# Packing the frequency rows of the spectral convolution to 57 complex values in DRAM and SBUF across all three stages

A Trainium2 kernel in raw Bass, reviewed for correctness before it was run.

## The reference

~~~python
import numpy as np
import jax
import jax.numpy as jnp
def _softmax(x, axis=-1):
    return jax.nn.softmax(x, axis=axis)
def _gelu(x):
    return jax.nn.gelu(x, approximate=True)
def _silu(x):
    return jax.nn.silu(x)
def _sigmoid(x):
    return jax.nn.sigmoid(x)
def _layernorm(x, axis=-1, eps=1e-5):
    m = jnp.mean(x, axis=axis, keepdims=True)
    v = jnp.var(x, axis=axis, keepdims=True)
    return (x - m) / jnp.sqrt(v + eps)
def _scatter_add(tgt, idx, src, axis=0):
    return tgt.at[idx].add(src)
def _segment_sum(src, seg, n):
    return jax.ops.segment_sum(src, seg, n)
kernel_name = 'mk_conv_preact_d4_conv_nchw64_3fa3f0'
def setup_inputs(seed: int = 0):
    np.random.seed(seed)
    _w = jnp.asarray
    def _rec_inputs():
        import jax
        import jax.numpy as jnp
        _gk = jax.random.key(seed)
        x = -8.268e-05 + 0.9999 * jax.random.normal(jax.random.fold_in(_gk, 1), (32, 64, 112, 112), jnp.float32)
        return x
    x = _rec_inputs()
    def _L0_conv_setup():
        import jax, jax.numpy as jnp
        import numpy as np
        key = jax.random.key(seed)
        k1, k2 = jax.random.split(key)
        x = jax.random.normal(k1, (64, 64, 112, 112), dtype=jnp.float32)
        weight = jax.random.normal(k2, (64, 64, 3, 3), dtype=jnp.float32) * 0.1
        alpha = jnp.ones((64, 1, 1), dtype=jnp.float32)
        return {'x': x, 'weight': weight, 'alpha': alpha}
    _L0_conv_all = _L0_conv_setup()
    _L0_conv_in = {k: v for k, v in _L0_conv_all.items() if k in ('weight', 'alpha', )}
    del _L0_conv_all
    def _L1_conv_setup():
        import jax, jax.numpy as jnp
        import numpy as np
        key = jax.random.key(seed)
        k1, k2 = jax.random.split(key)
        x = jax.random.normal(k1, (8, 64, 256, 512), dtype=jnp.float32)
        weight = jax.random.normal(k2, (64, 64, 64, 64, 2), dtype=jnp.float32) * 0.01
        return {'x': x, 'weight': weight}
    _L1_conv_all = _L1_conv_setup()
    _L1_conv_in = {k: v for k, v in _L1_conv_all.items() if k in ('weight', )}
    del _L1_conv_all
    def _L2_conv_setup():
        import jax, jax.numpy as jnp
        import numpy as np
        PADDING = (3, 3)
        STRIDE = (1, 1)
        key = jax.random.key(seed)
        k1, k2, k3 = jax.random.split(key, 3)
        B, Cin, H, W = (16, 64, 256, 256)
        Cout, kH, kW = (64, 7, 7)
        signal = jax.random.normal(k1, (B, Cin, H, W), dtype=jnp.float32)
        weight = jax.random.normal(k2, (Cout, Cin, kH, kW), dtype=jnp.float32) * 0.02
        bias = jax.random.normal(k3, (Cout,), dtype=jnp.float32) * 0.02
        return {'signal': signal, 'weight': weight, 'bias': bias}
    _L2_conv_all = _L2_conv_setup()
    _L2_conv_in = {k: v for k, v in _L2_conv_all.items() if k in ('weight', 'bias', )}
    del _L2_conv_all
    def _L3_conv_setup():
        import jax, jax.numpy as jnp
        import numpy as np
        WS = 8
        NH = 8
        DIM = 64
        HD = DIM // NH
        FF = 3
        KS = 5
        EPS = 1e-06
        def _norm(t):
            return jnp.sqrt(jnp.sum(t * t, axis=-1, keepdims=True))
        key = jax.random.key(seed)
        ks = jax.random.split(key, 9)
        B, C, H, W = (8, DIM, 256, 256)
        x = jax.random.normal(ks[0], (B, C, H, W), dtype=jnp.float32)
        qkv_w = jax.random.normal(ks[1], (3 * C, C), dtype=jnp.float32) * 0.02
        qkv_b = jax.random.normal(ks[2], (3 * C,), dtype=jnp.float32) * 0.02
        proj_w = jax.random.normal(ks[3], (C, C), dtype=jnp.float32) * 0.02
        proj_b = jax.random.normal(ks[4], (C,), dtype=jnp.float32) * 0.02
        scale = jax.random.normal(ks[5], (1, 1, C), dtype=jnp.float32) * 0.02
        pos_enc = jax.random.normal(ks[6], (1, WS * WS, C), dtype=jnp.float32) * 0.02
        dwc_w = jax.random.normal(ks[7], (HD, 1, KS, KS), dtype=jnp.float32) * 0.02
        dwc_b = jax.random.normal(ks[8], (HD,), dtype=jnp.float32) * 0.02
        return {'x': x, 'qkv_w': qkv_w, 'qkv_b': qkv_b, 'proj_w': proj_w, 'proj_b': proj_b, 'scale': scale, 'pos_enc': pos_enc, 'dwc_w': dwc_w, 'dwc_b': dwc_b}
    _L3_conv_all = _L3_conv_setup()
    _L3_conv_in = {k: v for k, v in _L3_conv_all.items() if k in ('qkv_w', 'qkv_b', 'proj_w', 'proj_b', 'scale', 'pos_enc', 'dwc_w', 'dwc_b', )}
    del _L3_conv_all
    return {
        "x": x,
        "L0_conv_weight": _L0_conv_in["weight"],
        "L0_conv_alpha": _L0_conv_in["alpha"],
        "L1_conv_weight": _L1_conv_in["weight"],
        "L2_conv_weight": _L2_conv_in["weight"],
        "L2_conv_bias": _L2_conv_in["bias"],
        "L3_conv_qkv_w": _L3_conv_in["qkv_w"],
        "L3_conv_qkv_b": _L3_conv_in["qkv_b"],
        "L3_conv_proj_w": _L3_conv_in["proj_w"],
        "L3_conv_proj_b": _L3_conv_in["proj_b"],
        "L3_conv_scale": _L3_conv_in["scale"],
        "L3_conv_pos_enc": _L3_conv_in["pos_enc"],
        "L3_conv_dwc_w": _L3_conv_in["dwc_w"],
        "L3_conv_dwc_b": _L3_conv_in["dwc_b"],
    }
def reference(x, L0_conv_weight, L0_conv_alpha, L1_conv_weight, L2_conv_weight, L2_conv_bias, L3_conv_qkv_w, L3_conv_qkv_b, L3_conv_proj_w, L3_conv_proj_b, L3_conv_scale, L3_conv_pos_enc, L3_conv_dwc_w, L3_conv_dwc_b):
    import jax
    import jax.numpy as jnp
    def _L0_conv_ref(x, weight, alpha):
        import jax, jax.numpy as jnp
        import numpy as np
        x_bin = jnp.sign(x)
        w_tern = jnp.round(jnp.tanh(weight))
        out = jax.lax.conv_general_dilated(x_bin, w_tern, window_strides=(1, 1), padding=((1, 1), (1, 1)), dimension_numbers=('NCHW', 'OIHW', 'NCHW'))
        return out * alpha
    def _L1_conv_ref(x, weight):
        import jax, jax.numpy as jnp
        import numpy as np
        B, C, H, W = x.shape
        O = weight.shape[1]
        x_ft = jnp.fft.rfft2(x, norm='ortho')
        full_w = x_ft.shape[-1]
        mlat = min(weight.shape[2], H // 2)
        mlon = min(weight.shape[3], full_w)
        xt = x_ft[:, :, :mlat, :mlon]
        w = jax.lax.complex(weight[:, :, :mlat, :mlon, 0], weight[:, :, :mlat, :mlon, 1])
        out_ft = jnp.einsum('bchw,cohw->bohw', xt, w)
        out_ft_full = jnp.zeros((B, O, H, full_w), dtype=out_ft.dtype)
        out_ft_full = out_ft_full.at[:, :, :mlat, :mlon].set(out_ft)
        return jnp.fft.irfft2(out_ft_full, s=(H, W), norm='ortho')
    def _L2_conv_ref(signal, weight, bias):
        import jax, jax.numpy as jnp
        import numpy as np
        PADDING = (3, 3)
        STRIDE = (1, 1)
        ph, pw = PADDING
        sh, sw = STRIDE
        kH, kW = (weight.shape[-2], weight.shape[-1])
        sig = jnp.pad(signal, ((0, 0), (0, 0), (ph, ph), (pw, pw)))
        Hp, Wp = (sig.shape[-2], sig.shape[-1])
        X = jnp.fft.rfftn(sig, axes=(-2, -1))
        K = jnp.fft.rfftn(weight, s=(Hp, Wp), axes=(-2, -1))
        Y = jnp.einsum('bchw,ochw->bohw', X, jnp.conj(K))
        y = jnp.fft.irfftn(Y, s=(Hp, Wp), axes=(-2, -1))
        out = y[..., :Hp - kH + 1:sh, :Wp - kW + 1:sw]
        out = out + bias[None, :, None, None]
        return out
    def _L3_conv_ref(x, qkv_w, qkv_b, proj_w, proj_b, scale, pos_enc, dwc_w, dwc_b):
        import jax, jax.numpy as jnp
        import numpy as np
        WS = 8
        NH = 8
        DIM = 64
        HD = DIM // NH
        FF = 3
        KS = 5
        EPS = 1e-06
        def _norm(t):
            return jnp.sqrt(jnp.sum(t * t, axis=-1, keepdims=True))
        B, C, H, W = x.shape
        xw = x.reshape(B, C, H // WS, WS, W // WS, WS)
        xw = xw.transpose(0, 2, 4, 3, 5, 1).reshape(-1, WS * WS, C)
        Bw, N, _ = xw.shape
        qkv = xw @ qkv_w.T + qkv_b
        q, k, v = jnp.split(qkv, 3, axis=-1)
        k = k + pos_enc
        q = jax.nn.relu(q) + EPS
        k = jax.nn.relu(k) + EPS
        sc = jax.nn.softplus(scale)
        q = q / sc
        k = k / sc
        qn, kn = (_norm(q), _norm(k))
        q = q ** FF
        k = k ** FF
        q = q / _norm(q) * qn
        k = k / _norm(k) * kn
        q = q.reshape(Bw, N, NH, HD).transpose(0, 2, 1, 3)
        k = k.reshape(Bw, N, NH, HD).transpose(0, 2, 1, 3)
        v = v.reshape(Bw, N, NH, HD).transpose(0, 2, 1, 3)
        kmean = k.mean(axis=2, keepdims=True)
        z = 1.0 / (jnp.einsum('bhnd,bhmd->bhnm', q, kmean) + EPS)
        s = N ** (-0.5)
        kv = jnp.einsum('bhnd,bhne->bhde', k * s, v * s)
        out = jnp.einsum('bhnd,bhde->bhne', q, kv) * z
        out = out.transpose(0, 2, 1, 3).reshape(Bw, N, C)
        vimg = v.reshape(Bw * NH, WS, WS, HD).transpose(0, 3, 1, 2)
        pad = KS // 2
        dwc = jax.lax.conv_general_dilated(vimg, dwc_w, window_strides=(1, 1), padding=[(pad, pad), (pad, pad)], feature_group_count=HD)
        dwc = dwc + dwc_b[None, :, None, None]
        dwc = dwc.reshape(Bw, C, N).transpose(0, 2, 1)
        out = out + dwc
        out = out @ proj_w.T + proj_b
        xr = out.reshape(B, H // WS, W // WS, WS, WS, C)
        xr = xr.transpose(0, 5, 1, 3, 2, 4).reshape(B, C, H, W)
        return xr
    def _gn(v, G=32, eps=1e-5):
        B_, C_, H_, W_ = v.shape
        g = v.reshape(B_, G, C_ // G, H_, W_)
        m = jnp.mean(g, axis=(2, 3, 4), keepdims=True)
        s = jnp.var(g, axis=(2, 3, 4), keepdims=True)
        return ((g - m) / jnp.sqrt(s + eps)).reshape(v.shape)
    def _ln_c(v, eps=1e-6):
        m = jnp.mean(v, axis=1, keepdims=True)
        s = jnp.var(v, axis=1, keepdims=True)
        return (v - m) / jnp.sqrt(s + eps)
    def _ln_t(v, eps=1e-5):
        m = jnp.mean(v, axis=-1, keepdims=True)
        s = jnp.var(v, axis=-1, keepdims=True)
        return (v - m) / jnp.sqrt(s + eps)
    def _to_tokens(v):
        B_, C_, H_, W_ = v.shape
        return v.reshape(B_, C_, H_ * W_).transpose(0, 2, 1)
    def _from_tokens(t, like):
        B_, C_, H_, W_ = like.shape
        return t.transpose(0, 2, 1).reshape(B_, C_, H_, W_)
    x = x + _L0_conv_ref(_gn(x), L0_conv_weight, L0_conv_alpha)
    x = x + _L1_conv_ref(_gn(x), L1_conv_weight)
    x = x + _L2_conv_ref(_gn(x), L2_conv_weight, L2_conv_bias)
    x = x + _L3_conv_ref(_gn(x), L3_conv_qkv_w, L3_conv_qkv_b, L3_conv_proj_w, L3_conv_proj_b, L3_conv_scale, L3_conv_pos_enc, L3_conv_dwc_w, L3_conv_dwc_b)
    return x
_drawn_inputs = setup_inputs
def setup_inputs(seed=0):
    import zlib
    import numpy as np
    out = dict(_drawn_inputs(seed))
    spreads = {'L0_conv_alpha': (1.0, 0.2)}
    factors = {'L2_conv_bias': 4.422,
     'L3_conv_qkv_w': 8.0,
     'L3_conv_qkv_b': 8.0,
     'L3_conv_proj_w': 8.0,
     'L3_conv_proj_b': 4.39,
     'L3_conv_scale': 8.0,
     'L3_conv_pos_enc': 8.0,
     'L3_conv_dwc_w': 8.0,
     'L3_conv_dwc_b': 8.0}
    for name, (base, spread) in spreads.items():
        noise = np.random.default_rng([zlib.crc32(name.encode()), seed]).standard_normal(out[name].shape)
        drawn = base * np.exp(spread * noise) if base else spread * noise
        out[name] = jnp.asarray(drawn.astype(out[name].dtype))
    for name, factor in factors.items():
        out[name] = (out[name] * factor).astype(out[name].dtype)
    return out
~~~

## The kernel before

This version passed the check below.

Parts that the change does not touch are left out, as marked.

~~~python
from contextlib import ExitStack
import numpy as np
import concourse.bass as bass
from concourse import mybir
ALU = mybir.AluOpType
ACT = mybir.ActivationFunctionType
AX = mybir.AxisListType
F32 = mybir.dt.float32
F16 = mybir.dt.float16
BF16 = mybir.dt.bfloat16
P = 128
C = 64
WS = 8
HEADS = 72
H = W = 112
J = H // 2
PIX = J * W
KH = H // 2
KW = W // 2 + 1
KP = KH // 2
FR = 2 * KW
FP = 128
ROWS = 4
CHUNKS = J // ROWS
N4 = ROWS * W
BANK = 512
GN_EPS = 1e-5
def above_zero(count):
    return not isinstance(count, int) or count > 0
class Count:
    def __init__(self):
        self.value = 0
    def next(self):
        self.value += 1
        return self.value
def constants():
    k, w = np.arange(KH), np.arange(KW)
    n = np.arange(H)
    ang = 2 * np.pi * np.outer(n, k) / H
    kh = k.reshape(KP // 2, 2, 2).transpose(0, 2, 1).reshape(-1)
    fwd_h = (np.stack([np.cos(ang), -np.sin(ang)], -1)[:, kh].reshape(H, 2 * KH) / H).reshape(J, 2, -1).transpose(1, 0, 2)
    fwd_h = fwd_h.reshape(H, -1)
    aw = 2 * np.pi * np.outer(n, w) / W
    fwd_w = np.concatenate([
        np.stack([np.cos(aw), -np.sin(aw)], -1).reshape(W, FR),
        np.stack([np.sin(aw), np.cos(aw)], -1).reshape(W, FR)], 1)
    inv_h = np.zeros((P, 2, H))
    inv_h[0:KH, 0], inv_h[64:64 + KH, 0] = np.cos(ang).T, -np.sin(ang).T
    inv_h[0:KH, 1], inv_h[64:64 + KH, 1] = np.sin(ang).T, np.cos(ang).T
    inv_w = np.zeros((P, W))
    twice = np.where((w == 0) | (w == W // 2), 1.0, 2.0)[:, None] / W
    inv_w[0:KW], inv_w[64:64 + KW] = np.cos(aw).T * twice, -np.sin(aw).T * twice
    p = np.arange(P)
    group = ((p[:, None] % C) // 2 == (p[None, :] % C) // 2) / 4.0
    head = (p[:, None] % C) // WS == np.arange(HEADS)[None, :] % WS
    tok = np.arange(P)
    win, y, x = tok // 64, tok % 64 // 8, tok % 8
    taps = np.zeros((P, 25, P))
    for t in range(25):
        ok = ((win[:, None] == win[None, :]) & (y[:, None] == y[None, :] + t // 5 - 2)
              & (x[:, None] == x[None, :] + t % 5 - 2))
        taps[:, t] = ok
    made = dict(fwd_h=fwd_h, fwd_w=fwd_w, inv_h=inv_h.reshape(P, 2 * H), inv_w=inv_w, group=group,
                head=head, ident=np.eye(P), taps=taps.reshape(P, 25 * P))
    return {k: np.ascontiguousarray(v, np.float32) for k, v in made.items()}
def pairs(eng, images, step):
    if images > 2:
        step(0)
    if images > 4:
        with eng.Fori(1, images // 2 - 1) as t:
            step(t)
def staged(eng, images, prep, step):
    def full(t):
        for odd in range(2):
            step(2 * t + odd, odd, True, True, True)
    prep(0, 0)
    step(-2, 0, True, True, False)
# ... lines 78 to 87 left out
X_PARTS = (4, 5, 6, 7, 8)
MEAN_AT = 10
SIGNS_AT = (10, 11, 12, 13)
VARIANCE_AT = 1
CENTER_AT = 12
FREQ_PARTS = ((0, 4), (4, 7))
def local_conv_and_forward_dft(nc, B, x, weight, alpha, cst, x1, xf):
    with ExitStack() as ctx:
        sb = lambda name, shape, dt=F32: ctx.enter_context(nc.sbuf_tensor("a_" + name, shape, dt))
        sem = lambda name: ctx.enter_context(nc.semaphore("a_" + name))
        ps = ctx.enter_context(nc.psum_tensor("a_ps", [P, 8, BANK], F32))
# ... lines 99 to 101 left out
        xh = sb("xh", [P, 2, C, W])
        yw = sb("yw", [P, 2, KH, C])
        freq = sb("freq", [P, KP, FP])
        wraw = sb("wraw", [C, C, 9])
        wpos = x1s[0:C].rearrange("p j w -> p (j w)")[:, 0:9 * C].rearrange("p (c t) -> p c t", t=9)
# ... lines 107 to 109 left out
        group = sb("group", [P, P])
        fh = sb("fh", [H, 2 * KH])
        fw = sb("fw", [W, 2, FR])
        alph = sb("alph", [P, 1])
        bnx = sb("bnx", [P, CHUNKS, 6])
# ... lines 115 to 146 left out
        GROUPS = C // 4 + KP // 4
# ... lines 148 to 150 left out
        def _(sp):
            for dst, src in ((wraw[:], weight.rearrange("o c h w -> o c (h w)")), (ident[:], cst["ident"]),
                             (group[:], cst["group"]), (fh[:], cst["fwd_h"]),
                             (fw[:], cst["fwd_w"].rearrange("h (r f) -> h r f", r=2)),
                             (alph[0:C], alpha), (alph[C:P], alpha)):
                sp.dma_start(dst, src).then_inc(cst_in, 16)
            def load(n, odd, half):
                src = x[bass.ds(n, 1)].rearrange("b c (s j) w -> s (b c) j w", s=2)[half]
                sp.dma_start(xc[C * half:C * half + C, odd], src).then_inc(x_in[odd], 16)
            def turn(n, odd):
                for half in range(2):
# ... lines 162 to 166 left out
                for hp in range(2):
                    src = x1[bass.ds(n, 1)].rearrange("b hp c j w -> hp (b j) c w")[hp]
                    sp.dma_start(xh[J * hp:J * hp + J, odd], src).then_inc(xh_in[odd], 16)
            for n in range(2):
                for half in range(2):
# ... lines 172 to 216 left out
        def _(dve):
            EDGE = 0.5493061443340549
# ... lines 219 to 310 left out
        def _(act):
# ... lines 312 to 328 left out
            def take(n, g):
# ... lines 330 to 338 left out
                for part, (lo, hi) in enumerate(FREQ_PARTS):
                    if g == lo and above_zero(16 * n):
                        act.wait_ge(freq_out[part], 16 * n)
                act.activation(freq[:, 4 * g:4 * g + 4, 0:FR],
                               ps[:, 4 + (C // 4 + g) % 3, 0:4 * FR].rearrange("p (k f) -> p k f", k=4), ACT.Copy,
                               scale=rstd[:]).then_inc(dft_copied, 1)
            def step(n, odd, conv, prep, rest):
# ... lines 346 to 359 left out
        def _(pe):
# ... lines 361 to 369 left out
                    pe.wait_ge(neg_mean, n)
                pe.matmul(ps[:, 3, 0:2], group[:], stx[:, odd], start=True, stop=True,
                          skip_group_check=True).then_inc(x_mean, 1)
            def conv_part(n, odd, c):
                pe.wait_ge(signed, 4 * n + (2 if ROWS * (c + 1) < J // 2 else 4))
                if above_zero(n * CHUNKS + max(c - 2, 0)):
                    pe.wait_ge(x1_done, n * CHUNKS + max(c - 2, 0))
                for t in range(6):
                    pr, kx = divmod(t, 3)
                    ins = pe.matmul(ps[:, c % 3, 0:N4], wst[:, pr, kx].rearrange("p q o -> p (q o)"),
                                    signs[:, odd, ROWS * c + pr:ROWS * c + pr + ROWS, kx:kx + W],
                                    start=(t == 0), stop=(t == 5))
                ins.then_inc(conv_done, 1)
            def spread(n, odd):
                pe.wait_ge(x1_stats, n + 1)
                if above_zero(n):
                    pe.wait_ge(x1_var, n)
                pe.matmul(ps[:, 7, 0:2], group[:], sty[:, odd], start=True, stop=True,
                          skip_group_check=True).then_inc(x1_group, 1)
            def dft(n, odd, g):
                if g == 0:
                    pe.wait_ge(xh_in[odd], 16 * (n + (2 - odd)))
                if g < C // 4:
                    if above_zero(n * GROUPS + max(g - 2, 0)):
                        pe.wait_ge(dft_copied, n * GROUPS + max(g - 2, 0))
                    for c in range(4):
                        ins = pe.matmul(ps[0:W, 4 + g % 3, H * c:H * c + H], xh[0:H, odd, 4 * g + c], fh[:],
                                        start=(c == 0), stop=(c == 3), skip_group_check=True)
                else:
                    pe.wait_ge(dft_copied, n * GROUPS + (g if g == C // 4 else g - 2))
                    k0 = 4 * (g - C // 4)
                    for k in range(k0, k0 + 4):
                        for r in range(2):
                            ins = pe.matmul(ps[:, 4 + g % 3, FR * (k % 4):FR * (k % 4) + FR],
                                            yw[0:W, r, 2 * k:2 * k + 2].rearrange("w k c -> w (k c)"), fw[:, r],
                                            start=(k % 4 == 0 and r == 0), stop=(k % 4 == 3 and r == 1),
                                            skip_group_check=True)
                ins.then_inc(dft_done, 1)
            def step(n, odd, conv, prep_next, rest):
                for c in range(CHUNKS):
                    if conv:
                        conv_part(n + 2, odd, c)
                    if rest and c == 0:
                        spread(n, odd)
                    if rest:
                        for g in group_at(c):
                            dft(n, odd, g)
                    if prep_next and c == MEAN_AT:
                        prep(n + 3, 1 - odd)
            staged(pe, B, prep, step)
def mix_frequencies(nc, B, weight, xf, yf):
    with ExitStack() as ctx:
        sb = lambda name, shape, dt=F32: ctx.enter_context(nc.sbuf_tensor("b_" + name, shape, dt))
        sem = lambda name: ctx.enter_context(nc.semaphore("b_" + name))
        ps = ctx.enter_context(nc.psum_tensor("b_ps", [P, 8, BANK], F32))
        wt = sb("wt", [P, 2, C, 2, FP // 2, 2])
        xs = sb("xs", [P, B, FP // 2, 2])
        xt = sb("xt", [P, 2, KW, 3, B])
        ys = sb("ys", [P, C, FP // 2])
        w_loaded = [sem("w_loaded0"), sem("w_loaded1")]
        x_loaded = sem("x_loaded")
        turned = sem("turned")
        mixed = [sem("mixed_low"), sem("mixed_high")]
        copied = [sem("copied_low"), sem("copied_high")]
        stored = sem("stored")
        padded = sem("padded")
        PER = BANK // C
        GROUPS = -(-KW // PER)
        block = ctx.enter_context(nc.Block())
        @block.sync
        def _(sp):
            def load_w(m, odd):
                for half in range(2):
                    if above_zero((m - 1) * 2 * GROUPS):
                        sp.wait_ge(mixed[half], (m - 1) * 2 * GROUPS)
                        sp.nop(nofuse=True)
                src = weight.rearrange("c o (m two u) w r -> two m c o u w r", two=2, u=2)
                for half in range(2):
                    sp.dma_start(wt[C * half:C * half + C, odd].rearrange("p o u w r -> p o (u w r)"),
                                 src[half, bass.ds(m, 1)].rearrange("m c o u w r -> (m c) o (u w r)")
                                 ).then_inc(w_loaded[odd], 16)
            def load_x(k):
                if above_zero(k):
                    sp.wait_ge(turned, k)
                    sp.nop(nofuse=True)
                sp.dma_start(xs[:], xf[bass.ds(k, 1)].rearrange("k p b f -> (k p) (b f)")).then_inc(x_loaded, 16)
            load_w(0, 0)
            load_x(0)
            load_w(1, 1)
            for k in range(1, 4):
                load_x(k)
            with sp.Fori(0, KP // 4 - 1) as t:
                for odd in range(2):
                    load_w(2 * t + (2 + odd), odd)
                    for u in range(2):
                        load_x(4 * t + (4 + 2 * odd + u))
        @block.gpsimd
        def _(pool):
            pool.memset(ys[:], 0.0).then_inc(padded, 1)
            def store(m, u):
                k = 2 * m + u
                for half in range(2):
                    pool.wait_ge(copied[half], (k + 1) * GROUPS)
                    pool.nop(nofuse=True)
                for half in range(2):
                    for r in range(2):
                        rows = slice(C * half + B * r, C * half + B * r + B)
                        there = yf[:, r, bass.ds(4 * m + (2 * half + u), 1)]
                        pool.dma_start(there.rearrange("b k o w -> (b k) (o w)"), ys[rows].rearrange("p o w -> p (o w)")
                                       ).then_inc(stored, 16)
            store(0, 0)
# ... lines 481 to 485 left out
        def take(eng, copy, half, between):
            def body(k, odd):
                if above_zero(64 * k):
                    eng.wait_ge(stored, 64 * k)
                for g in range(GROUPS):
                    lo, hi = g * PER, min(g * PER + PER, KW)
                    eng.wait_ge(mixed[half], k * GROUPS + (g + 1))
                    rows = slice(C * half, C * half + 2 * B)
                    copy(ys[rows, :, lo:hi].rearrange("p o w -> p w o"),
                         ps[rows, 4 * half + g % 4, 0:C * (hi - lo)].rearrange("p (w o) -> p w o", o=C)
                         ).then_inc(copied[half], 1)
# ... lines 497 to 510 left out
        def _(dve):
            def turn(k, odd):
                dve.wait_ge(x_loaded, 16 * (k + 1))
                for half in range(2):
                    if above_zero((k - 1) * GROUPS):
                        dve.wait_ge(mixed[half], (k - 1) * GROUPS)
                by_freq = xs[:, :, 0:KW].rearrange("p b w r -> p r w b")
                dve.tensor_scalar(xt[:, odd, :, 0], by_freq[:, 1], -1.0, None, ALU.mult)
                dve.tensor_copy(xt[:, odd, :, 1], by_freq[:, 0])
# ... lines 520 to 524 left out
        def _(pe):
            def body(m, odd, u):
# ... lines 527 to 529 left out
                for g in range(GROUPS):
                    lo, hi = g * PER, min(g * PER + PER, KW)
                    for half in range(2):
                        if above_zero(k * GROUPS + (g - 3)):
                            pe.wait_ge(copied[half], k * GROUPS + (g - 3))
                            pe.nop(nofuse=True)
                    for f in range(lo, hi):
                        at = C * (f - lo)
                        for r in range(2):
                            for half in range(2):
                                rows = slice(C * half, C * half + C)
                                ins = pe.matmul(ps[C * half:C * half + 2 * B, 4 * half + g % 4, at:at + C],
                                                xt[rows, u, f, 1 - r:3 - r].rearrange("p r b -> p (r b)"),
                                                wt[rows, odd, :, u, f, r], start=(f == lo and r == 0),
                                                stop=(f == hi - 1 and r == 1), skip_group_check=True)
                                if f == hi - 1 and r == 1:
# ... lines 546 to 553 left out
TOK = WS * WS
A7 = H // (2 * WS)
Q7 = W // (2 * WS)
QTOK = Q7 * 2 * TOK
QW = W // 4
PW = QW + 2
CROWS = 8
RING = 24
NQ = CROWS * QW
PRODUCTS = (("o", 0, 2), ("o", 2, 2), ("o", 1, 2), ("a", 1, 2), ("a", 0, 2), ("a", 2, 2), ("c", 1, 2), ("c", 0, 2),
            ("c", 2, 1))
CONV_BANKS = (0, 1, 6, 7)
GROUPS = 5
PLANE = {"c": 0, "o": 3, "a": 6}
E_AT, X0_AT, X2_AT, SLOTS = 9, 7, 13, 14
HALVES = 3
FIRST_TAP = [sum(taps for _, _, taps in PRODUCTS[:p]) for p in range(len(PRODUCTS))]
TAPS = sum(taps for _, _, taps in PRODUCTS)
CONV_MMS = TAPS * 4 * 3
NP = len(PRODUCTS)
ORDER = [(p, i) for p in range(NP) for i in range(12 * PRODUCTS[p][2])]
FIRST_ORDER = sorted(ORDER, key=lambda o: o[0] < NP - 1 and o[1] >= 3 * PRODUCTS[o[0]][2] or 2 * (o[0] == NP - 1))
NB, NT = HALVES, NP - HALVES
EARLY = 4
COPIED = (1, 4, 7, 10)
HALF_ROWS = ((slice(0, C), slice(C, P), 2), (slice(C, P), slice(0, C), 1))
NCH = 15
EPS = 1e-6
SPREAD_DVE = 5
def prepare_weights(nc, args, cst, to):
    with ExitStack() as ctx:
        sb = lambda name, shape, dt=F32: ctx.enter_context(nc.sbuf_tensor("w_" + name, shape, dt))
        sem = lambda name: ctx.enter_context(nc.semaphore("w_" + name))
        ps = ctx.enter_context(nc.psum_tensor("w_ps", [P, 8, BANK], F32))
# ... lines 588 to 615 left out
        LOADS = [
            (to["ident"][:], cst["ident"]), (to["group"][:], cst["group"]), (to["head"][:], cst["head"]),
            (to["inv_h"][:], cst["inv_h"].rearrange("p (r h) -> p r h", r=2)), (to["inv_w"][:], cst["inv_w"]),
            (taps[:], cst["taps"].rearrange("p (t q) -> p t q", t=25)),
            (conv_w[0:C], args["L2_conv_weight"].rearrange("o c h w -> o c (h w)")),
# ... lines 621 to 635 left out
        def _(sp):
            for dst, src in LOADS:
                if len(src.shape) == 1:
                    src = src.rearrange("(c i) -> c i", i=1)
                sp.dma_start(dst, src).then_inc(loaded, 16)
        @block.gpsimd
        def _(pool):
# ... lines 643 to 741 left out
            ins.then_inc(put, 1)
            for ky in range(7):
                dve.wait_ge(high_put, ky + 1)
                for q in range(2):
                    ins = dve.tensor_tensor(place(1, ky, q), turned_taps(ky), place(0, ky, q), ALU.subtract)
                ins.then_inc(split, 1)
            for t in range(25):
                for d in range(SPREAD_DVE):
                    if t == 0:
                        ins = dve.tensor_scalar(to["spread"][:, d], taps[:, t], stencil[:, d, t:t + 1], None, ALU.mult)
                    else:
                        ins = dve.scalar_tensor_tensor(to["spread"][:, d], taps[:, t], stencil[:, d, t:t + 1],
                                                       to["spread"][:, d], ALU.mult, ALU.add)
                ins.then_inc(dve_at, 1)
                dve.wait_ge(dve_at, done.next())
            dve.wait_ge(bias_sum, 1)
            dve.tensor_tensor(to["pbias"][:], ps[:, 7, 0:1], pb[:], ALU.add)
PIECES = (14, 26, 38, 52, 72, 112, 188)
FIRST_PIECES = (0, 40, 0, 64, 0, 150, 188)
STAT_BANK = (4, 2)
def image_steps(eng, images, bring, both, last):
    def step(t):
        for odd in range(2):
            bring(2 * t + (1 + odd), 1 - odd)
            both(2 * t + (1 + odd), 1 - odd, True)
    bring(0, 0)
    both(0, 0, False)
    pairs(eng, images, step)
    bring(images - 1, 1)
    both(images - 1, 1, True)
    last(images, 0)
def large_conv_and_attention(nc, B, args, cst, x1, yf, out):
    with ExitStack() as keep:
        sb = lambda name, shape, dt=F32: keep.enter_context(nc.sbuf_tensor("c_" + name, shape, dt))
        ident = sb("ident", [P, P])
        group = sb("group", [P, P])
        head = sb("head", [P, HEADS])
        inv_h = sb("inv_h", [P, 2, H])
        inv_w = sb("inv_w", [P, W])
        wst = sb("wst", [P, 2, 4, TAPS, 2, C], F16)
        unscale = sb("unscale", [P, 1])
        cbias = sb("cbias", [P, 1])
        wqkv = sb("wqkv", [P, 3, C])
        wproj = sb("wproj", [P, C])
        bqk = sb("bqk", [P, 2, C])
        bv = sb("bv", [P, C])
        epsc = sb("epsc", [P, C])
        spread = sb("spread", [P, WS, P])
        pbias = sb("pbias", [P, 1])
        prepare_weights(nc, args, cst, dict(
            ident=ident, group=group, head=head, inv_h=inv_h, inv_w=inv_w, wst=wst, unscale=unscale,
            cbias=cbias, wqkv=wqkv, wproj=wproj, bqk=bqk, bv=bv, epsc=epsc, spread=spread, pbias=pbias))
        sem = lambda name: keep.enter_context(nc.semaphore("c_" + name))
        ps = keep.enter_context(nc.psum_tensor("c_ps", [P, 8, BANK], F32))
        xr = sb("xr", [P, 2, J, W])
        ys = sb("ys", [P, C, FP // 2])
        xp_all = sb("xp", [P, 2 * 9 * (RING + 3) * PW], F16)
        xp = xp_all[:].rearrange("p (s k j w) -> p s k j w", s=2, k=9, j=RING + 3)
        z = xp_all[:, 0:2 * H * C].bitcast(F32).rearrange("p (h c) -> p h c", h=H)
        tn = sb("tn", [P, 2, SLOTS, ROWS, PW])
        bs = sb("bs", [P, 3, NQ])
        sm = sb("sm", [P, 2, NQ])
        bn2 = sb("bn2", [P, CHUNKS, 6])
        bn3 = sb("bn3", [P, CHUNKS, 6])
        mv = sb("mv", [P, 2])
        st = sb("st", [P, 2])
        gst = sb("gst", [P, 4])
        nrm = sb("nrm", [P, 2, 2])
        xn = sb("xn", [P, 2 * Q7, TOK])
        qk = sb("qk", [P, 2, Q7, 2, C])
        v = sb("v", [P, WS + 1, 2 * Q7, WS])
        sq = sb("sq", [P, 2, Q7, 2, C])
        cube = sb("cube", [P, Q7, 2, 2, C])
        s2 = sb("s2", [P, 2 * Q7, 2])
        s6 = sb("s6", [P, 2 * Q7, 2])
        fac = sb("fac", [P, 2 * Q7, 2])
        qt = sb("qt", [P, QTOK])
        kvm = sb("kvm", [P, 2, Q7, HEADS])
        inv = sb("inv", [P, 2, Q7, WS])
        att = qt[:].rearrange("p (q r d h) -> p q r d h", q=Q7, r=2, d=WS)
        att_t = att.rearrange("p q r d h -> p (q r) (d h)")
        dw = sq[:].rearrange("p r q k c -> p (r q k c)")[:, 0:QTOK].rearrange("p (d w h) -> p d w h", d=WS, h=WS)
        o2 = kvm[:].rearrange("p w q x -> p (w q x)")[:, 0:8 * W].rearrange("p (j x) -> p j x", j=8)
        x1_in = [sem("x1_in0"), sem("x1_in1")]
        x1_end = [sem("x1_end0"), sem("x1_end1")]
        out_done = [sem("out_done0"), sem("out_done1")]
        names = """ys_in zeros c1_done c1_taken c2_done differed padded x2_done bn_at stats_done grouped var_done std_done
            rstd_done normed normed_low hi_done lo_done prod_done b_taken t_taken added x3_done xn_done qkv_done qk_taken
            u_done u2_done s2_done q3_done k3_done u6_done s6_done ratio_at ratio_done f_done scaled dwc_done qt_done qt_taken
            kv_done kvm_done num_done den_done inv_done ones x2_stats mul_done att_done turned_back back_taken
            proj_done o2_done xo_done dw_taken bn3_done x2_copied x2_put""".split()
        s = type("Semaphores", (), {n: sem(n) for n in names})
        block = keep.enter_context(nc.Block())
        spans = [(ROWS * k, min(ROWS * (k + 1), J + 3)) for k in range(NCH)]
        def ring(k):
            lo, hi = spans[k]
            at = lo % RING
            places = [(at, hi - lo)]
            if lo and at == 0:
                places.append((RING, 3))
            return places
        def pad_put(k):
            return tn[:, k % 2, PLANE["o"] + 1:SLOTS:X0_AT - PLANE["o"] - 1, :, 1:1 + QW]
        def pad_get(odd):
            return xr[:, odd].rearrange("p j (i r) -> p r j i", r=4)
        def x2_copy(i):
            return kvm[:].rearrange("p w q x -> p (w q x)")[:, N4 * (i % 2):N4 * (i % 2) + N4]
        def sums(c, p, n=1):
            return ps[:, CONV_BANKS[(GROUPS * c + p // 2) % 4], NQ * (p % 2):NQ * (p % 2) + NQ * n]
        def phases(xr, odd, c):
            return xr[:, odd, CROWS * c:CROWS * c + CROWS].rearrange("p j (i r) -> p r j i", r=4)
        @block.sync
        def _(sp):
            def load_ys(n):
                if above_zero(16 * n):
                    sp.wait_ge(s.c1_done, 16 * n)
                    sp.nop(nofuse=True)
                for r in range(2):
                    src = yf[bass.ds(n, 1), r].rearrange("b k o w -> (b k) o w")
                    sp.dma_start(ys[64 * r:64 * r + KH], src).then_inc(s.ys_in, 16)
            def load_x1(n, odd, a):
                sp.dma_start(xr[:, odd, 8 * a:8 * a + 8],
                             x1[bass.ds(n, 1)].rearrange("b hp c j w -> (b hp c) j w")[:, 8 * a:8 * a + 8]
                             ).then_inc((x1_in if a < A7 - 1 else x1_end)[odd], 16)
            def load_next(t, odd, a):
                p = (odd + a) % 2
                sp.wait_ge(out_done[p], (A7 * t + ((A7 * odd + a - p) // 2 + 1)) * 32)
                sp.nop(nofuse=True)
                load_x1(2 * t + (2 + odd), odd, a)
            def store(t, odd, more):
                n = 2 * t + odd
                for a in range(A7):
                    sp.wait_ge(s.xo_done, n * A7 + (a + 1))
                    sp.nop(nofuse=True)
                    for hp in range(2):
                        dst = out[bass.ds(n, 1), :, 16 * a:16 * a + 16].rearrange(
                            "b c (j hp) w -> hp (b c) j w", hp=2)[hp]
                        sp.dma_start(dst, xr[C * hp:C * hp + C, odd, 8 * a:8 * a + 8]).then_inc(out_done[(odd + a) % 2], 16)
                    if more and a:
                        load_next(t, odd, a - 1)
                if more:
                    load_next(t, odd, A7 - 1)
            sp.wait_ge(s.zeros, 1)
            load_ys(0)
            for a in range(A7):
                load_x1(0, 0, a)
            load_ys(1)
            for a in range(A7):
                load_x1(1, 1, a)
            def step(t):
                for odd in range(2):
                    load_ys(2 * t + (2 + odd))
                    store(t, odd, True)
            pairs(sp, B, step)
            store(B // 2 - 1, 0, False)
            store(B // 2 - 1, 1, False)
            for p in range(2):
                sp.wait_ge(out_done[p], B // 2 * (A7 * 32))
        @block.tensor
        def _(pe):
            at = [0]
            pe.wait_ge(s.ones, 1)
            def conv_some(n, upto):
                while at[0] < upto:
                    c, i = divmod(at[0], CONV_MMS)
                    p, i = FIRST_ORDER[i] if c == 0 else ORDER[i]
                    kind, f, taps = PRODUCTS[p]
                    t, part = divmod(i, 3)
                    pr, k = divmod(t, taps)
                    chunk = n * A7 + c
                    if i == 0:
                        if p == 0:
                            pe.wait_ge(s.lo_done, n * NCH + (2 if c == 0 else min(2 * c + 3, NCH)))
                        if p == 8:
                            pe.wait_ge(s.b_taken, NB * chunk + 2)
                        elif c and p == 0:
                            pe.wait_ge(s.t_taken, NT * (chunk - 1) + 1)
                        elif c and p % 2 == 0:
                            pe.wait_ge(s.t_taken, NT * (chunk - 1) + min(p + 1, NT))
                        elif p == 0 and above_zero(n):
                            pe.wait_ge(s.t_taken, NT * chunk)
                    elif c == 0 and p == 0 and i == 3 * taps:
                        pe.wait_ge(s.lo_done, n * NCH + 3)
                    ws, xs = ((0, 0), (0, 1), (1, 0))[part]
                    row = CROWS * c % RING + pr
                    col = k + (kind == "o")
                    ins = pe.matmul(sums(c, p), wst[:, ws, pr, FIRST_TAP[p] + k].rearrange("p q o -> p (q o)"),
                                    xp[:, xs, PLANE[kind] + f, row:row + CROWS, col:col + QW],
                                    start=(i == 0 and p % 2 == 0), stop=(i == 12 * taps - 1), skip_group_check=True)
                    if i == 12 * taps - 1:
                        ins.then_inc(s.prod_done, 1)
                    at[0] += 1
            def stats(count, which):
                pe.wait_ge(s.stats_done, count + 1)
                if above_zero(count):
                    pe.wait_ge(s.rstd_done, count)
                pe.matmul(ps[:, STAT_BANK[which], 0:2], group[:], st[:], start=True, stop=True).then_inc(s.grouped, 1)
            def bring(n, odd):
                row = (n - 1) * A7
                if above_zero(row):
                    numerator(row - 1)
                pe.wait_ge(s.ys_in, 32 * (n + 1))
                if above_zero(n):
                    pe.wait_ge(s.t_taken, n * (A7 * NT))
                for g in range(16):
                    if above_zero(row):
                        if g == 8:
                            turn_back(row - 1)
                        if g == 12:
                            give_back(row - 1)
                    if g >= 4:
                        pe.wait_ge(s.c1_taken, n * 16 + (g - 3))
                        pe.nop(nofuse=True)
                    for o in range(4 * g, 4 * g + 4):
                        for r in range(2):
                            ins = pe.matmul(ps[64 * r:64 * r + 64, CONV_BANKS[g % 4], H * (o % 4):H * (o % 4) + H],
                                            ys[0:120, o], inv_h[0:120, r],
                                            start=(o % 4 == 0), stop=(o % 4 == 3), skip_group_check=True)
                    ins.then_inc(s.c1_done, 1)
                if above_zero(n):
                    if above_zero(row):
                        pe.wait_ge(s.qt_taken, row)
                    stats(2 * n - 1, 1)
                pe.wait_ge(s.c1_taken, n * 16 + 16)
                for g in range(CHUNKS):
                    if g >= 4:
                        taken = [c for c in range(g - 3) if c not in COPIED]
                        pe.wait_ge(s.x2_done, n * (CHUNKS - len(COPIED)) + len(taken))
                        copied = g - 3 - len(taken)
                        if copied:
                            pe.wait_ge(s.x2_copied, n * len(COPIED) + copied)
                    for j in range(4 * g, 4 * g + 4):
                        ins = pe.matmul(ps[:, CONV_BANKS[g % 4], W * (j % 4):W * (j % 4) + W],
                                        z[:, 2 * j:2 * j + 2].rearrange("p h c -> p (h c)"), inv_w[:],
                                        start=(j % 4 == 0), stop=(j % 4 == 3), skip_group_check=True)
                    ins.then_inc(s.c2_done, 1)
                if above_zero(n):
                    project(row, 0)
                    if above_zero(row):
                        pe.wait_ge(s.o2_done, row)
                stats(2 * n, 0)
                if above_zero(n):
                    project(row, 1)
            def project(l, g):
                if g == 0:
                    pe.wait_ge(s.xn_done, l + 1)
                    if above_zero(l):
                        pe.wait_ge(s.qt_taken, l)
                else:
                    pe.wait_ge(s.qk_taken, 4 * l + g)
                for q in range(2 * g, min(2 * g + 2, Q7)):
                    for r in range(2):
                        rows = slice(C * r, C * r + C)
                        ins = pe.matmul(ps[:, 2 + r, 3 * C * (q % 2):3 * C * (q % 2) + 3 * C],
                                        xn[rows, 2 * q:2 * q + 2].rearrange("p w t -> p (w t)"),
                                        wqkv[rows].rearrange("p k c -> p (k c)"),
                                        start=(q % 2 == 0), stop=(q % 2 == 1 or q == Q7 - 1), skip_group_check=True)
                ins.then_inc(s.qkv_done, 1)
            def numerator(l):
                pe.wait_ge(s.kvm_done, 2 * l + 2)
                pe.nop(nofuse=True)
                for q in range(Q7):
                    for w in range(2):
                        for r in range(2):
                            rows = slice(C * r, C * r + C)
                            ins = pe.matmul(ps[TOK * w:TOK * w + TOK, 4 + r, HEADS * q:HEADS * q + HEADS],
                                            qt[rows, P * q + TOK * w:P * q + TOK * w + TOK], kvm[rows, w, q],
                                            start=(q == 0), stop=(q == Q7 - 1), skip_group_check=True)
                ins.then_inc(s.num_done, 1)
            def turn_back(l):
                pe.wait_ge(s.att_done, l + 1)
                for q in range(Q7):
# ... lines 1014 to 1517 left out
        def _(pool):
            pool.memset(tn[:], 0.0)
            pool.memset(ys[:], 0.0).then_inc(s.zeros, 1)
            pool.memset(v[:, WS], 1.0).then_inc(s.ones, 1)
            def bring(n, odd):
# ... lines 1523 to 1604 left out
def build(nc, a, cst, x1, xf, yf, out):
    B = a["x"].shape[0]
# ... lines 1607 to 1610 left out
def kernel(**inputs):
# ... lines 1612 to 1618 left out
    for name, a in inputs.items():
        arrays[f"in_{name}"] = a = _np.ascontiguousarray(a)
        args[name] = nc.dram_tensor(f"in_{name}", a.shape, f32, kind="ExternalInput").ap()
    for name, a in constants().items():
        arrays[f"cst_{name}"] = a
        cst[name] = nc.dram_tensor(f"cst_{name}", a.shape, f32, kind="ExternalInput").ap()
    B = inputs["x"].shape[0]
    x1 = nc.dram_tensor("x1", (B, 2, C, J, W), f32, kind="Internal").ap()
    xf = nc.dram_tensor("xf", (KP, P, B, FP), f32, kind="Internal").ap()
    yf = nc.dram_tensor("yf", (B, 2, KH, C, FP // 2), f32, kind="Internal").ap()
    out = nc.dram_tensor("out", (B, C, H, W), f32, kind="ExternalOutput").ap()
# ... lines 1630 to 1632 left out
~~~

## The change

The half-spectrum of a 112-wide row has `KW` = 57 complex values, but the buffers carried 64, so every transfer through `xf` and `yf` moved padding. The change sets `FP = FR` (114), which packs `freq`, `xf`, `xs`, both `ys` tensors and `yf`, while the weight tile keeps the 64 columns that the weight tensor really has. The inverse transform still wants 64 output partitions per half. It therefore reads a 64-wide window at `KW * o` of the packed rows, with one spare zero channel behind the last, and relies on the zero rows of `inv_w` to drop the seven extra values.

~~~diff
--- before.py
+++ after.py
@@ -18,9 +18,9 @@
 KH = H // 2
 KW = W // 2 + 1
 KP = KH // 2
 FR = 2 * KW
-FP = 128
+FP = FR
 ROWS = 4
 CHUNKS = J // ROWS
 N4 = ROWS * W
 BANK = 512
@@ -421,9 +421,9 @@
     with ExitStack() as ctx:
         sb = lambda name, shape, dt=F32: ctx.enter_context(nc.sbuf_tensor("b_" + name, shape, dt))
         sem = lambda name: ctx.enter_context(nc.semaphore("b_" + name))
         ps = ctx.enter_context(nc.psum_tensor("b_ps", [P, 8, BANK], F32))
-        wt = sb("wt", [P, 2, C, 2, FP // 2, 2])
+        wt = sb("wt", [P, 2, C, 2, 64, 2])
         xs = sb("xs", [P, B, FP // 2, 2])
         xt = sb("xt", [P, 2, KW, 3, B])
         ys = sb("ys", [P, C, FP // 2])
         w_loaded = [sem("w_loaded0"), sem("w_loaded1")]
@@ -793,9 +793,10 @@
             cbias=cbias, wqkv=wqkv, wproj=wproj, bqk=bqk, bv=bv, epsc=epsc, spread=spread, pbias=pbias))
         sem = lambda name: keep.enter_context(nc.semaphore("c_" + name))
         ps = keep.enter_context(nc.psum_tensor("c_ps", [P, 8, BANK], F32))
         xr = sb("xr", [P, 2, J, W])
-        ys = sb("ys", [P, C, FP // 2])
+        ys = sb("ys", [P, C + 1, KW])
+        ys_flat = ys[:].rearrange("p o w -> p (o w)")
         xp_all = sb("xp", [P, 2 * 9 * (RING + 3) * PW], F16)
         xp = xp_all[:].rearrange("p (s k j w) -> p s k j w", s=2, k=9, j=RING + 3)
         z = xp_all[:, 0:2 * H * C].bitcast(F32).rearrange("p (h c) -> p h c", h=H)
         tn = sb("tn", [P, 2, SLOTS, ROWS, PW])
@@ -857,9 +858,9 @@
                     sp.wait_ge(s.c1_done, 16 * n)
                     sp.nop(nofuse=True)
                 for r in range(2):
                     src = yf[bass.ds(n, 1), r].rearrange("b k o w -> (b k) o w")
-                    sp.dma_start(ys[64 * r:64 * r + KH], src).then_inc(s.ys_in, 16)
+                    sp.dma_start(ys[64 * r:64 * r + KH, 0:C], src).then_inc(s.ys_in, 16)
             def load_x1(n, odd, a):
                 sp.dma_start(xr[:, odd, 8 * a:8 * a + 8],
                              x1[bass.ds(n, 1)].rearrange("b hp c j w -> (b hp c) j w")[:, 8 * a:8 * a + 8]
                              ).then_inc((x1_in if a < A7 - 1 else x1_end)[odd], 16)
@@ -954,9 +955,9 @@
                         pe.nop(nofuse=True)
                     for o in range(4 * g, 4 * g + 4):
                         for r in range(2):
                             ins = pe.matmul(ps[64 * r:64 * r + 64, CONV_BANKS[g % 4], H * (o % 4):H * (o % 4) + H],
-                                            ys[0:120, o], inv_h[0:120, r],
+                                            ys_flat[0:120, KW * o:KW * o + 64], inv_h[0:120, r],
                                             start=(o % 4 == 0), stop=(o % 4 == 3), skip_group_check=True)
                     ins.then_inc(s.c1_done, 1)
                 if above_zero(n):
                     if above_zero(row):
~~~

## The check

The check is the build for the chip, then a run in the instruction-level simulator with its race detector on. The run must end, and the outputs must be finite and agree with the reference within bounds. The ways it can end:

A. it passes
B. a data race: two accesses to the same memory (SBUF, PSUM or DRAM) that nothing orders, a PSUM bank conflict among them
C. a semaphore race: a wait that different increments can meet, or an increment or clear that is not ordered with a wait and can change what the wait sees
D. deadlock or hang: instructions wait on each other for ever, whether the build finds the cycle, the simulator stops, or the run times out
E. NaN or inf turns up in an output or on the way
F. wrong values: finite, but they differ from the reference by more than the check allows
G. a read of memory that was never written or still holds another tile's data, or an access out of bounds
H. the build refuses the kernel: no space, an operand or instruction that the hardware rules do not allow, or a check of the builder such as low-precision accumulation
I. the chip stops the program with an error

## The review, before the run

**Stationary window in the inverse height transform (least trusted).**
- `ys_flat[0:120, KW * o:KW * o + 64]` takes the 57 values of channel o and the first seven of channel o+1.
- For o = 63 the window ends at 3591 + 64 = 3655. The row holds 65 · 57 = 3705, so the read stays in bounds.
- Rows 56 to 63 and channel 64 are never loaded. `pool.memset(ys[:], 0.0).then_inc(s.zeros, 1)` fills them.
- Order: the sync engine waits on `zeros` before its first load, and the tensor engine waits on `ys_in` at 32·(n+1). The memset therefore precedes the reads.

**Seven foreign columns.**
- They land on PSUM partitions 57–63 and 121–127, which held zeros before. They now hold finite sums from the next channel.
- They travel into `z`, which is contracted over all 128 partitions with `inv_w`.
- `inv_w` starts as `np.zeros((P, W))` and only rows `0:KW` and `64:64 + KW` are set, so those partitions meet exact zeros. Finite times zero adds nothing.
- The output is still 64 partitions at 0 or 64, and `start`/`stop` are unchanged.

**Operand rules.** The start of the window is 228·o bytes, a multiple of 4. The Trainium skill's SBUF page asks only for a multiple of the element size, so float32 is legal at odd channels. Steps are 1, and partitions come from dim 0.

**Reuse of `ys` in stage three.** `load_ys(n)` waits for `c1_done` at 16·n. That covers all 16 groups of the previous image, including the look-ahead into channel o+1. The two loads give 32 per image, as the wait expects.

**Load shapes.** `ys[64 * r:64 * r + KH, 0:C]` is [56, 64, 57], and `yf[n, r]` gives [56, 64, 57]. The spare channel is not touched.

**Weight tile.** The source is `o (u w r)` with w = 64. Left on `FP // 2` it would have become 57 and mismatched. It is now a literal 64, and reads use f below 57.

**Frequency input.**
- `xs` is [128, 32, 57, 2], or 3648 values per partition, and the `xf` slice gives 32·114 = 3648. Its 4-D to 2-D pairing is as before.
- `xs[:, :, 0:KW]` is now the whole tensor.
- The order through `x_loaded`, `turned` and `mixed` is untouched.

**Stage-two output.** `ys[rows, :, lo:hi]` with hi at most 57 fills the packed row. The store of 64·57 values matches `yf`. The memset there is now redundant but still ordered as before.

**Stage-one output.** `freq[:, 4 * g:4 * g + 4, 0:FR]` now covers complete rows, so nothing unwritten can be stored. Rows of 456 bytes fall below the 512-byte line-rate size in the skill's DMA page, which costs speed only.

**Space and semaphores.** The stage-three `ys` falls from 16384 to 14820 bytes per partition, and `freq`, `xs` and the stage-two `ys` also shrink. No increment, wait or loop bound changes.

**Residual doubt.** The code that zeroes or stores `freq` is not shown. A memset over `freq[:, :, FR:FP]` would now be empty and could be refused. An alias of `freq` that needs the old 3584 words would break too. The visible style clears whole tensors (`ys[:]`, `tn[:]`). The weight tile was handled separately, which suggests that every use of `FP` was visited.

Chances: A 86%, B 2%, C 1%, D 1%, E 2%, F 2%, G 2%, H 4%, I 0%.

Forecast: A

## The result

The version passed the check. It also gave the right result on a Trainium2 chip.

## An earlier try

An earlier version of this change was refused by the build:

~~~text
AssertionError: matmul output partition dimension mismatch: expected 57 (lhsT free dimension), but got 64
  line 900, in large_conv_and_attention: @block.tensor
  line 1092, in _: image_steps(pe, B, bring, both, last)
  line 767, in image_steps: bring(0, 0)
  line 957, in bring: ins = pe.matmul(ps[64 * r:64 * r + 64, CONV_BANKS[g % 4], H * (o % 4):H * (o % 4) + H],
~~~

From that version to this one:

~~~diff
--- before.py
+++ after.py
@@ -788,19 +788,20 @@
         epsc = sb("epsc", [P, C])
         spread = sb("spread", [P, WS, P])
         pbias = sb("pbias", [P, 1])
         prepare_weights(nc, args, cst, dict(
             ident=ident, group=group, head=head, inv_h=inv_h, inv_w=inv_w, wst=wst, unscale=unscale,
             cbias=cbias, wqkv=wqkv, wproj=wproj, bqk=bqk, bv=bv, epsc=epsc, spread=spread, pbias=pbias))
         sem = lambda name: keep.enter_context(nc.semaphore("c_" + name))
         ps = keep.enter_context(nc.psum_tensor("c_ps", [P, 8, BANK], F32))
         xr = sb("xr", [P, 2, J, W])
-        ys = sb("ys", [P, C, FP // 2])
+        ys = sb("ys", [P, C + 1, KW])
+        ys_flat = ys[:].rearrange("p o w -> p (o w)")
         xp_all = sb("xp", [P, 2 * 9 * (RING + 3) * PW], F16)
         xp = xp_all[:].rearrange("p (s k j w) -> p s k j w", s=2, k=9, j=RING + 3)
         z = xp_all[:, 0:2 * H * C].bitcast(F32).rearrange("p (h c) -> p h c", h=H)
         tn = sb("tn", [P, 2, SLOTS, ROWS, PW])
         bs = sb("bs", [P, 3, NQ])
         sm = sb("sm", [P, 2, NQ])
         bn2 = sb("bn2", [P, CHUNKS, 6])
         bn3 = sb("bn3", [P, CHUNKS, 6])
         mv = sb("mv", [P, 2])
@@ -852,19 +853,19 @@
             return xr[:, odd, CROWS * c:CROWS * c + CROWS].rearrange("p j (i r) -> p r j i", r=4)
         @block.sync
         def _(sp):
             def load_ys(n):
                 if above_zero(16 * n):
                     sp.wait_ge(s.c1_done, 16 * n)
                     sp.nop(nofuse=True)
                 for r in range(2):
                     src = yf[bass.ds(n, 1), r].rearrange("b k o w -> (b k) o w")
-                    sp.dma_start(ys[64 * r:64 * r + KH], src).then_inc(s.ys_in, 16)
+                    sp.dma_start(ys[64 * r:64 * r + KH, 0:C], src).then_inc(s.ys_in, 16)
             def load_x1(n, odd, a):
                 sp.dma_start(xr[:, odd, 8 * a:8 * a + 8],
                              x1[bass.ds(n, 1)].rearrange("b hp c j w -> (b hp c) j w")[:, 8 * a:8 * a + 8]
                              ).then_inc((x1_in if a < A7 - 1 else x1_end)[odd], 16)
             def load_next(t, odd, a):
                 p = (odd + a) % 2
                 sp.wait_ge(out_done[p], (A7 * t + ((A7 * odd + a - p) // 2 + 1)) * 32)
                 sp.nop(nofuse=True)
                 load_x1(2 * t + (2 + odd), odd, a)
@@ -949,19 +950,19 @@
                             turn_back(row - 1)
                         if g == 12:
                             give_back(row - 1)
                     if g >= 4:
                         pe.wait_ge(s.c1_taken, n * 16 + (g - 3))
                         pe.nop(nofuse=True)
                     for o in range(4 * g, 4 * g + 4):
                         for r in range(2):
                             ins = pe.matmul(ps[64 * r:64 * r + 64, CONV_BANKS[g % 4], H * (o % 4):H * (o % 4) + H],
-                                            ys[0:120, o], inv_h[0:120, r],
+                                            ys_flat[0:120, KW * o:KW * o + 64], inv_h[0:120, r],
                                             start=(o % 4 == 0), stop=(o % 4 == 3), skip_group_check=True)
                     ins.then_inc(s.c1_done, 1)
                 if above_zero(n):
                     if above_zero(row):
                         pe.wait_ge(s.qt_taken, row)
                     stats(2 * n - 1, 1)
                 pe.wait_ge(s.c1_taken, n * 16 + 16)
                 for g in range(CHUNKS):
                     if g >= 4:
~~~

## Which parts matter

Each of these was run through the same check:

- the change without its part at lines 22 to 22 (from `FP = 128`) of the kernel before: was refused by the build ("AssertionError: in_.size() = 229376, out.size() = 204288 in_.shape = (56, 64, 64), out.shape = (56, 64, 57) /   line 1611, in build: large_conv_and_attention(nc, B, a, cst, x1, yf, out) /   line 854, in large_conv_and_attention: @block.sync")
- the change without its part at lines 425 to 425 (from `wt = sb("wt", [P, 2, C, 2, FP // 2, 2])`) of the kernel before: was refused by the build ("AssertionError: in_.size() = 1048576, out.size() = 933888 in_.shape = (64, 64, 256), out.shape = (64, 64, 228) /   line 1610, in build: mix_frequencies(nc, B, a["L1_conv_weight"], xf, yf) /   line 439, in mix_frequencies: @block.sync")
- the change without its part at lines 861 to 861 (from `sp.dma_start(ys[64 * r:64 * r + KH], src).then_inc(s.ys_in, 16)`) of the kernel before: was refused by the build ("AssertionError: in_.size() = 204288, out.size() = 207480 in_.shape = (56, 64, 57), out.shape = (56, 65, 57) /   line 1611, in build: large_conv_and_attention(nc, B, a, cst, x1, yf, out) /   line 854, in large_conv_and_attention: @block.sync")

## Why

**The window reads 64 values from a 57-value pitch.** The matmul takes `ys_flat[0:120, KW * o:KW * o + 64]` as its stationary operand. Its free width sets the number of output partitions, and the output is `ps[64 * r:64 * r + 64, ...]`. The earlier try kept `ys[0:120, o]`, which is 57 wide after packing, and the build refused it with "expected 57 (lhsT free dimension), but got 64". Reading on into the next channel restores the 64.

**Bounds.** The last channel, o = 63, starts at 3591, and its window ends at 3655. With `ys = sb("ys", [P, C + 1, KW])` a row holds 3705 values. With only C channels it would hold 3648, and the window would run seven values past the end. That version was not run.

**The spare channel must be written.** No DMA fills channel 64. `pool.memset(ys[:], 0.0).then_inc(s.zeros, 1)` does, and it clears rows 56 to 63 as well. The sync engine runs `sp.wait_ge(s.zeros, 1)` before `load_ys(0)`, and the tensor engine waits for `32 * (n + 1)` on `ys_in` before it reads. A memset of only the first C channels would leave seven values for o = 63 that this stage never wrote. The check has an ending of its own for such a read: a read of memory that was never written or still holds another tile's data. That was not run either.

**The foreign sums meet zero weights.** For r = 0 and r = 1 the extra columns land on partitions 57–63 and 121–127. If the copies, which are not shown, take all 128 partitions, their values reach `z`. The width transform contracts `z` over all 128 partitions against `inv_w`. That matrix starts as `np.zeros((P, W))`, and only `inv_w[0:KW], inv_w[64:64 + KW]` are filled. The foreign sums are finite, so they add nothing. Non-zero weights in those rows would mix channels.

**Reuse of `ys`.** `sp.wait_ge(s.c1_done, 16 * n)` precedes each load after the first image's. One image gives 16 increments, one on the last matmul of each group of four channels. The look-ahead into channel o + 1 belongs to the same image and is covered. The two loads of an image add 32 to `ys_in`, and the next pair is issued only after the tensor engine has used the first, so the counts cannot mix.

**The shapes must move together.** Three runs with one part left out decide this; the build refused each.
- With `FP = 128` kept, `yf` has 64 columns against 57 in `ys`: (56, 64, 64) against (56, 64, 57).
- With `FP // 2` kept in `wt`, the tile has 228 values per channel pair where the weight supplies 256. The weight's frequency-column axis is 64 whatever `FP` is.
- With the load left on `ys[64 * r:64 * r + KH]`, the destination has 65 channels against 64. `0:C` keeps the DMA off the spare channel.

**Stages one and two.** `freq[:, 4 * g:4 * g + 4, 0:FR]` now writes whole rows of `freq`. The stage-two copies fill columns up to `KW`, which is now the whole row of that `ys`. No wait, increment or loop bound changed.

**Not settled.** The spare channel, the memset and the zero rows of `inv_w` were never removed in a run, so their necessity is read from the code. The copies from PSUM into `z` and the stores of `freq` are left out of the listing. Nothing shown measures the time saved.

## On a chip

A simulator pass alone would leave open whether the chip accepts float32 stationary reads at odd channels and the rows of 456 bytes. The Trainium skill's SBUF page asks only for alignment to the element size, and its DMA page says that transfers below 512 bytes lose line rate and cause read-modify-write. The run on a Trainium2 chip gave the right result, so of these two points the cost stays open.

## The review in hindsight

The forecast of A was right. Two steps decided it: the bound "For o = 63 the window ends at 3591 + 64 = 3655" against 3705, and the trace of the seven foreign columns to the zero rows of `inv_w`. The review also saw that `wt` must not follow `FP` and that the load must stop at `C`. The runs with those parts left out confirm both.

One link was left unsaid. The review says that the memset fills channel 64, and separately that finite times zero adds nothing. It does not join the two: without that memset the window would read values that this stage never wrote, which the zero rows do not mend.

The residual doubt about other uses of `FP` was fair, since the code that stores `freq` is left out. The passing run closes it.

## What to carry to other kernels

When padding is removed from a buffer, list every consumer that took its width from the padding. A matmul's stationary width fixes its output partitions, and a tensor whose own axis is 64 must not follow the new constant. If a window may spill into the next row, check the end of the last window in numbers. Check also that the spilled values are written and finite, and that the later weights for them are exact zeros.
